# Start-up of the expert pipeline: constant and grid loads issued from the sync queue, first slot's layer 1 placed ahead of the second slot's transpose

A Trainium2 kernel in raw Bass, reviewed for correctness before it was run.

## The reference

~~~python
import numpy as np
import jax
import jax.numpy as jnp
def _softmax(x, axis=-1):
    return jax.nn.softmax(x, axis=axis)
def _gelu(x):
    return jax.nn.gelu(x, approximate=True)
def _silu(x):
    return jax.nn.silu(x)
def _sigmoid(x):
    return jax.nn.sigmoid(x)
def _layernorm(x, axis=-1, eps=1e-05):
    m = jnp.mean(x, axis=axis, keepdims=True)
    v = jnp.var(x, axis=axis, keepdims=True)
    return (x - m) / jnp.sqrt(v + eps)
def _scatter_add(tgt, idx, src, axis=0):
    return tgt.at[idx].add(src)
def _segment_sum(src, seg, n):
    return jax.ops.segment_sum(src, seg, n)
kernel_name = 'mk_cond_seq_d2_seqx_r4_0108dc'
def setup_inputs(seed: int=0):
    np.random.seed(seed)
    _w = jnp.asarray
    def _rec_inputs():
        import jax
        import jax.numpy as jnp
        _rk = jax.random.key(seed)
        x = -0.0002928 + 1 * jax.random.normal(jax.random.fold_in(_rk, 1), (8, 256, 256), jnp.float32)
        _lenS = 256 - jax.random.randint(jax.random.fold_in(_rk, 7), (8,), 0, max(1, 256 // 4) + 1, jnp.int32)
        _lenS2 = 256 - jax.random.randint(jax.random.fold_in(_rk, 8), (8,), 0, max(1, 256 // 4) + 1, jnp.int32)
        itok_B_6_14 = jax.random.randint(jax.random.fold_in(_rk, 11), (8,), 6, 15, jnp.int32)
        condB_dt = jax.random.uniform(jax.random.fold_in(_rk, 12), (8,), jnp.float32, 0.0, 0.981965)
        return (x, itok_B_6_14, condB_dt)
    x, itok_B_6_14, condB_dt = _rec_inputs()
    def _L0_cond_setup():
        import jax, jax.numpy as jnp
        import numpy as np
        D = 256
        E = 8
        FF = 1024
        TOPK = 2
        S = 32
        SE = 64
        SH = 128
        B, T = (2, 512)
        def _forward(x, subject_ids, ln_g, ln_b, subj_emb, hyp_w1, hyp_b1, hyp_w2, hyp_b2, sty_w1, sty_b1, sty_w2, sty_b2, router_w, exp_w1, exp_b1, exp_w2, exp_b2):
            mu = x.mean(-1, keepdims=True)
            var = x.var(-1, keepdims=True)
            h = (x - mu) * jax.lax.rsqrt(var + 1e-05) * ln_g + ln_b
            m_t = h.mean(1, keepdims=True)
            v_t = h.var(1, keepdims=True)
            h_norm = (h - m_t) * jax.lax.rsqrt(v_t + 1e-08)
            se = subj_emb[subject_ids]
            hyp = jax.nn.relu(se @ hyp_w1 + hyp_b1) @ hyp_w2 + hyp_b2
            sty = jax.nn.relu(hyp @ sty_w1 + sty_b1) @ sty_w2 + sty_b2
            gamma, beta = jnp.split(sty, 2, axis=-1)
            gamma = jax.nn.softplus(gamma) + 1e-08
            h = h_norm * gamma[:, None, :] + beta[:, None, :]
            h_flat = h.reshape(-1, D)
            probs = jax.nn.softmax(h_flat @ router_w, axis=-1)
            gates, idx = jax.lax.top_k(probs, TOPK)
            gates = gates / gates.sum(-1, keepdims=True)
            N = h_flat.shape[0]
            combine = jnp.zeros((N, E), h_flat.dtype).at[jnp.arange(N)[:, None], idx].add(gates)
            hid = jax.nn.relu(jnp.einsum('nd,edf->nef', h_flat, exp_w1) + exp_b1)
            eout = jnp.einsum('nef,efd->ned', hid, exp_w2) + exp_b2
            y = jnp.einsum('ned,ne->nd', eout, combine)
            return x + y.reshape(x.shape)
        key = jax.random.key(seed)
        ks = jax.random.split(key, 16)
        n = lambda k, sh, s=0.02: jax.random.normal(k, sh, dtype=jnp.float32) * s
        return {'x': jax.random.normal(ks[0], (B, T, D), dtype=jnp.float32), 'subject_ids': jax.random.randint(ks[1], (B,), 0, S), 'ln_g': jnp.ones((D,), jnp.float32), 'ln_b': jnp.zeros((D,), jnp.float32), 'subj_emb': n(ks[2], (S, SE)), 'hyp_w1': n(ks[3], (SE, SH), 1.0 / np.sqrt(SE)), 'hyp_b1': jnp.zeros((SH,), jnp.float32), 'hyp_w2': n(ks[4], (SH, SH), 1.0 / np.sqrt(SH)), 'hyp_b2': jnp.zeros((SH,), jnp.float32), 'sty_w1': n(ks[5], (SH, SH // 2), 1.0 / np.sqrt(SH)), 'sty_b1': jnp.zeros((SH // 2,), jnp.float32), 'sty_w2': n(ks[6], (SH // 2, 2 * D), 1.0 / np.sqrt(SH // 2)), 'sty_b2': jnp.zeros((2 * D,), jnp.float32), 'router_w': n(ks[7], (D, E), 1.0 / np.sqrt(D)), 'exp_w1': n(ks[8], (E, D, FF), 1.0 / np.sqrt(D)), 'exp_b1': jnp.zeros((E, FF), jnp.float32), 'exp_w2': n(ks[9], (E, FF, D), 1.0 / np.sqrt(FF)), 'exp_b2': jnp.zeros((E, D), jnp.float32)}
    _L0_cond_all = _L0_cond_setup()
    _L0_cond_in = {k: v for k, v in _L0_cond_all.items() if k in ('ln_g', 'ln_b', 'subj_emb', 'hyp_w1', 'hyp_b1', 'hyp_w2', 'hyp_b2', 'sty_w1', 'sty_b1', 'sty_w2', 'sty_b2', 'router_w', 'exp_w1', 'exp_b1', 'exp_w2', 'exp_b2')}
    del _L0_cond_all
    def _L1_cond_setup():
        import jax, jax.numpy as jnp
        import numpy as np
        B, NX, NY = (16, 256, 256)
        def _grad(f, axis):
            fm = jnp.moveaxis(f, axis, -1)
            g = (jnp.roll(fm, -1, -1) - jnp.roll(fm, 1, -1)) * 0.5
            g0 = (-3.0 * fm[..., 0] + 4.0 * fm[..., 1] - fm[..., 2]) * 0.5
            gN = (3.0 * fm[..., -1] - 4.0 * fm[..., -2] + fm[..., -3]) * 0.5
            g = g.at[..., 0].set(g0).at[..., -1].set(gN)
            return jnp.moveaxis(g, -1, axis)
        def _grad2(f, axis):
            fm = jnp.moveaxis(f, axis, -1)
            g = jnp.roll(fm, -1, -1) - 2.0 * fm + jnp.roll(fm, 1, -1)
            g0 = 2.0 * fm[..., 0] - 5.0 * fm[..., 1] + 4.0 * fm[..., 2] - fm[..., 3]
            gN = 2.0 * fm[..., -1] - 5.0 * fm[..., -2] + 4.0 * fm[..., -3] - fm[..., -4]
            g = g.at[..., 0].set(g0).at[..., -1].set(gN)
            return jnp.moveaxis(g, -1, axis)
        key = jax.random.key(seed)
        k1, k2, k3, k4 = jax.random.split(key, 4)
        f = jax.random.uniform(k1, (B, NX, NY), dtype=jnp.float32)
        A_grid = jax.random.normal(k2, (2, NX, NY), dtype=jnp.float32)
        B_grid = jax.random.uniform(k3, (3, NX, NY), dtype=jnp.float32)
        dt = jax.random.uniform(k4, (B,), dtype=jnp.float32)
        return {'f': f, 'A_grid': A_grid, 'B_grid': B_grid, 'dt': dt}
    _L1_cond_all = _L1_cond_setup()
    _L1_cond_in = {k: v for k, v in _L1_cond_all.items() if k in ('A_grid', 'B_grid')}
    del _L1_cond_all
    return {'x': x, 'itok_B_6_14': itok_B_6_14, 'condB_dt': condB_dt, 'L0_cond_ln_g': _L0_cond_in['ln_g'], 'L0_cond_ln_b': _L0_cond_in['ln_b'], 'L0_cond_subj_emb': _L0_cond_in['subj_emb'], 'L0_cond_hyp_w1': _L0_cond_in['hyp_w1'], 'L0_cond_hyp_b1': _L0_cond_in['hyp_b1'], 'L0_cond_hyp_w2': _L0_cond_in['hyp_w2'], 'L0_cond_hyp_b2': _L0_cond_in['hyp_b2'], 'L0_cond_sty_w1': _L0_cond_in['sty_w1'], 'L0_cond_sty_b1': _L0_cond_in['sty_b1'], 'L0_cond_sty_w2': _L0_cond_in['sty_w2'], 'L0_cond_sty_b2': _L0_cond_in['sty_b2'], 'L0_cond_router_w': _L0_cond_in['router_w'], 'L0_cond_exp_w1': _L0_cond_in['exp_w1'], 'L0_cond_exp_b1': _L0_cond_in['exp_b1'], 'L0_cond_exp_w2': _L0_cond_in['exp_w2'], 'L0_cond_exp_b2': _L0_cond_in['exp_b2'], 'L1_cond_A_grid': _L1_cond_in['A_grid'], 'L1_cond_B_grid': _L1_cond_in['B_grid']}
def reference(x, itok_B_6_14, condB_dt, L0_cond_ln_g, L0_cond_ln_b, L0_cond_subj_emb, L0_cond_hyp_w1, L0_cond_hyp_b1, L0_cond_hyp_w2, L0_cond_hyp_b2, L0_cond_sty_w1, L0_cond_sty_b1, L0_cond_sty_w2, L0_cond_sty_b2, L0_cond_router_w, L0_cond_exp_w1, L0_cond_exp_b1, L0_cond_exp_w2, L0_cond_exp_b2, L1_cond_A_grid, L1_cond_B_grid):
    import jax
    import jax.numpy as jnp
    def _L0_cond_ref(x, subject_ids, ln_g, ln_b, subj_emb, hyp_w1, hyp_b1, hyp_w2, hyp_b2, sty_w1, sty_b1, sty_w2, sty_b2, router_w, exp_w1, exp_b1, exp_w2, exp_b2):
        import jax, jax.numpy as jnp
        import numpy as np
        D = 256
        E = 8
        FF = 1024
        TOPK = 2
        S = 32
        SE = 64
        SH = 128
        B, T = (2, 512)
        def _forward(x, subject_ids, ln_g, ln_b, subj_emb, hyp_w1, hyp_b1, hyp_w2, hyp_b2, sty_w1, sty_b1, sty_w2, sty_b2, router_w, exp_w1, exp_b1, exp_w2, exp_b2):
            mu = x.mean(-1, keepdims=True)
            var = x.var(-1, keepdims=True)
            h = (x - mu) * jax.lax.rsqrt(var + 1e-05) * ln_g + ln_b
            m_t = h.mean(1, keepdims=True)
            v_t = h.var(1, keepdims=True)
            h_norm = (h - m_t) * jax.lax.rsqrt(v_t + 1e-08)
            se = subj_emb[subject_ids]
            hyp = jax.nn.relu(se @ hyp_w1 + hyp_b1) @ hyp_w2 + hyp_b2
            sty = jax.nn.relu(hyp @ sty_w1 + sty_b1) @ sty_w2 + sty_b2
            gamma, beta = jnp.split(sty, 2, axis=-1)
            gamma = jax.nn.softplus(gamma) + 1e-08
            h = h_norm * gamma[:, None, :] + beta[:, None, :]
            h_flat = h.reshape(-1, D)
            probs = jax.nn.softmax(h_flat @ router_w, axis=-1)
            gates, idx = jax.lax.top_k(probs, TOPK)
            gates = gates / gates.sum(-1, keepdims=True)
            N = h_flat.shape[0]
            combine = jnp.zeros((N, E), h_flat.dtype).at[jnp.arange(N)[:, None], idx].add(gates)
            hid = jax.nn.relu(jnp.einsum('nd,edf->nef', h_flat, exp_w1) + exp_b1)
            eout = jnp.einsum('nef,efd->ned', hid, exp_w2) + exp_b2
            y = jnp.einsum('ned,ne->nd', eout, combine)
            return x + y.reshape(x.shape)
        return _forward(x, subject_ids, ln_g, ln_b, subj_emb, hyp_w1, hyp_b1, hyp_w2, hyp_b2, sty_w1, sty_b1, sty_w2, sty_b2, router_w, exp_w1, exp_b1, exp_w2, exp_b2)
    def _L1_cond_ref(f, A_grid, B_grid, dt):
        import jax, jax.numpy as jnp
        import numpy as np
        B, NX, NY = (16, 256, 256)
        def _grad(f, axis):
            fm = jnp.moveaxis(f, axis, -1)
            g = (jnp.roll(fm, -1, -1) - jnp.roll(fm, 1, -1)) * 0.5
            g0 = (-3.0 * fm[..., 0] + 4.0 * fm[..., 1] - fm[..., 2]) * 0.5
            gN = (3.0 * fm[..., -1] - 4.0 * fm[..., -2] + fm[..., -3]) * 0.5
            g = g.at[..., 0].set(g0).at[..., -1].set(gN)
            return jnp.moveaxis(g, -1, axis)
        def _grad2(f, axis):
            fm = jnp.moveaxis(f, axis, -1)
            g = jnp.roll(fm, -1, -1) - 2.0 * fm + jnp.roll(fm, 1, -1)
            g0 = 2.0 * fm[..., 0] - 5.0 * fm[..., 1] + 4.0 * fm[..., 2] - fm[..., 3]
            gN = 2.0 * fm[..., -1] - 5.0 * fm[..., -2] + 4.0 * fm[..., -3] - fm[..., -4]
            g = g.at[..., 0].set(g0).at[..., -1].set(gN)
            return jnp.moveaxis(g, -1, axis)
        Af = A_grid[None] * f[:, None]
        Bf = B_grid[None] * f[:, None]
        gradv_Af = _grad(Af[:, 0], 1) + _grad(Af[:, 1], 2)
        gradvv_Bf = _grad2(Bf[:, 0], 1) + _grad2(Bf[:, 1], 2) + _grad(_grad(Bf[:, 2], 2), 1) + _grad(_grad(Bf[:, 2], 1), 2)
        df = -gradv_Af + gradvv_Bf * 0.5
        f_new = f + df * dt[:, None, None]
        return jnp.maximum(f_new, 0.0)
    x = _L0_cond_ref(x, itok_B_6_14, L0_cond_ln_g, L0_cond_ln_b, L0_cond_subj_emb, L0_cond_hyp_w1, L0_cond_hyp_b1, L0_cond_hyp_w2, L0_cond_hyp_b2, L0_cond_sty_w1, L0_cond_sty_b1, L0_cond_sty_w2, L0_cond_sty_b2, L0_cond_router_w, L0_cond_exp_w1, L0_cond_exp_b1, L0_cond_exp_w2, L0_cond_exp_b2)
    x = _L1_cond_ref(x, L1_cond_A_grid, L1_cond_B_grid, condB_dt)
    return x
_drawn_inputs = setup_inputs
def setup_inputs(seed=0):
    import zlib
    import numpy as np
    out = dict(_drawn_inputs(seed))
    spreads = {'L0_cond_ln_g': (1.0, 0.2),
     'L0_cond_ln_b': (0.0, 0.1),
     'L0_cond_hyp_b1': (0.0, 0.1),
     'L0_cond_hyp_b2': (0.0, 0.1),
     'L0_cond_sty_b1': (0.0, 0.1),
     'L0_cond_sty_b2': (0.0, 0.1),
     'L0_cond_exp_b1': (0.0, 0.1),
     'L0_cond_exp_b2': (0.0, 0.1)}
    factors = {}
    for name, (base, spread) in spreads.items():
        noise = np.random.default_rng([zlib.crc32(name.encode()), seed]).standard_normal(out[name].shape)
        drawn = base * np.exp(spread * noise) if base else spread * noise
        out[name] = jnp.asarray(drawn.astype(out[name].dtype))
    for name, factor in factors.items():
        out[name] = (out[name] * factor).astype(out[name].dtype)
    return out
~~~

## The kernel before

This version passed the check below.

Parts that the change does not touch are left out, as marked.

~~~python
from contextlib import ExitStack
import numpy as np
import concourse.bass as bass
from concourse import mybir
ALU = mybir.AluOpType
ACT = mybir.ActivationFunctionType
F32 = mybir.dt.float32
F32R = mybir.dt.float32r
BF16 = mybir.dt.bfloat16
I32 = mybir.dt.int32
AX_X = mybir.AxisListType.X
P = 128
NB, T, D = 8, 256, 256
N = NB * T
NJ = N // P
KD = D // P
E, FF, TOPK = 8, 1024, 2
S_SUB, SE, SH = 32, 64, 128
FB = FF // P
ST = 256
TB = ST // P
NS = N * TOPK // ST + E - 1
NC = NS * TB
BANKS = FB // 2
EMPTY = 8192.0
C_IDENT = 0
C_PART = C_IDENT + P
C_BEFORE = C_PART + 2
C_EXPERT = C_BEFORE + P
C_SLOT = C_EXPERT + NJ * E
C_FRONT = C_SLOT + NS * E
C_D1 = C_FRONT
C_D2 = C_D1 + KD * T
C_EDGE = C_D2 + KD * T
C_ALL = C_EDGE + 24
# ... lines 36 to 45 left out
def constants():
# ... lines 47 to 50 left out
    c[:, C_EXPERT:C_EXPERT + NJ * E] = np.tile(np.arange(E), NJ)
# ... lines 52 to 63 left out
SMALL = {}
# ... lines 65 to 69 left out
SMALL_ALL = sum(v[1] for v in SMALL.values())
# ... lines 71 to 80 left out
def moe_then_stencil(nc, x, ids, dt, exp_w1, exp_b1, exp_w2, exp_b2, a_grid, b_grid, small, consts, out):
    h_rows = nc.dram_tensor("h_rows", (N, D), F32, kind="Internal").ap()
    y_rows = nc.dram_tensor("y_rows", (TOPK * N, D), F32, kind="Internal").ap()
    ctx = ExitStack()
    with ctx:
        def sb(name, shape, dt_=F32):
            return ctx.enter_context(nc.sbuf_tensor(name, shape, dt_))
        def sem(name):
            return ctx.enter_context(nc.semaphore(name))
        psum = ctx.enter_context(nc.psum_tensor("psum", [P, 8, 512], F32))
# ... lines 91 to 108 left out
        with ExitStack() as phase:
            def own(name, shape, dt_=F32):
                return phase.enter_context(nc.sbuf_tensor(name, shape, dt_))
            raw_a = own("raw_a", [P, 2, 2048])
            raw_b = own("raw_b", [P, 2, 2048])
            w_split = own("w_split", [P, 2, 2, 2, 2048], F32R)
            hid = own("hid", [P, 2, 2, FB, ST], F32R)
            relu = own("relu", [P, 2, 2, ST])
            slot_h = own("slot_h", [P, 2, 2, KD, ST], F32R)
            gathered = own("gathered", [P, 2, TB, D])
            y_sb = own("y_sb", [P, 2, TB, D])
            b1_cur = own("b1_cur", [P, 2, FB])
            src_cur = own("src_cur", [P, 2, TB], I32)
            dst_cur = own("dst_cur", [P, 2, TB], I32)
        w1_raw = [raw_a[:, i, :] for i in range(2)]
        w2_raw = [raw_b[:, i, :] for i in range(2)]
        with ExitStack() as phase:
            def own(name, shape, dt_=F32):
                return phase.enter_context(nc.sbuf_tensor(name, shape, dt_))
# ... lines 128 to 205 left out
        with ExitStack() as phase:
            def own(name, shape, dt_=F32):
                return phase.enter_context(nc.sbuf_tensor(name, shape, dt_))
# ... lines 209 to 215 left out
        sty_in = sem("sty_in")
        exp_in = sem("exp_in")
        grid_in = sem("grid_in")
        chain = sem("chain")
        half_set = sem("half_set")
# ... lines 221 to 254 left out
        src_ok, dst_ok = sem("src_ok"), sem("dst_ok")
        rows_in = [sem(f"rows_in{i}") for i in range(2)]
        y_out = [sem(f"y_out{i}") for i in range(2)]
        y_in = [[sem(f"y{c}_in{i}") for i in range(2)] for c in range(TOPK)]
# ... lines 259 to 265 left out
        x_tok = x.rearrange("b (q p) d -> p (b q) d", p=P)
        out_tok = out.rearrange("b (q p) d -> p (b q) d", p=P)
        h_rows_tok = h_rows.rearrange("(j p) d -> p j d", p=P)
        y_rows_tok = y_rows.rearrange("(c j p) d -> c p j d", c=TOPK, p=P)
        w1_of = exp_w1.rearrange("e (k p) f -> p e k f", p=P)
        w2_of = exp_w2.rearrange("e (p b) d -> p e (b d)", b=FB)
        block = ctx.enter_context(nc.Block())
        NPAIR = NB // 2
        LOOP = range(1, (NS - 1) // 2)
        assert NS % 2 == 1
        STYLE = 5
        CHUNK = 8
        LATE = NB // 2
        def rows_taken(b):
            return (htok_ok, b + 1) if b < LATE else (htok_late, b + 1 - LATE)
        JOINED = (2, 3)
        def kept(g):
            return (t_gf0, 1) if g == 0 else (t_gf, g)
        @block.sync
        def _(sp):
            for i in range(4):
                sp.dma_start(x_sb[:, 4 * i:4 * i + 4, :], x_tok[:, 4 * i:4 * i + 4, :]).then_inc(x_in[i], 16)
                if i == 0:
                    sp.dma_start(small_sb[:, :], small).then_inc(sty_in, 16)
            for b in range(NB):
                sp.wait_ge(*rows_taken(b))
                for j in range(2 * b, 2 * b + 2):
                    sp.dma_start(h_rows_tok[:, j, :].rearrange("p (k n) -> p k n", k=KD),
                                 h_tok[:, j, :, 0:P]).then_inc(hrows_out, 16)
            def weights(s, par):
                e = sp.value_load(e_idx[0:1, bass.DynSlice(s, 1)], min_val=0, max_val=E - 1)
                sp.wait_ge(w1_hi, s - 1)
                sp.wait_ge(w1_lo, s - 1)
                sp.dma_start(w1_raw[par].rearrange("p (k f) -> p k f", k=KD),
                             w1_of[:, bass.DynSlice(e, 1), :, :].rearrange("p e k f -> p (e k) f")
                             ).then_inc(w1_in[par], 16)
                sp.wait_ge(w2_hi, s - 1)
                sp.wait_ge(w2_lo, s - 1)
                sp.dma_start(w2_raw[par], w2_of[:, bass.DynSlice(e, 1), :].rearrange("p e n -> p (e n)")
                             ).then_inc(w2_in[par], 16)
            sp.wait_ge(e_ok, 1)
            sp.wait_ge(back_t, NB)
            first_e = [sp.value_load(e_idx[0:1, s:s + 1], min_val=0, max_val=E - 1) for s in range(2)]
            for s in range(2):
                sp.dma_start(w1_raw[s].rearrange("p (k f) -> p k f", k=KD),
                             w1_of[:, bass.DynSlice(first_e[s], 1), :, :].rearrange("p e k f -> p (e k) f")
                             ).then_inc(w1_in[s], 16)
            sp.wait_ge(rows_in[0], 32)
            for s in range(2):
                sp.dma_start(w2_raw[s], w2_of[:, bass.DynSlice(first_e[s], 1), :].rearrange("p e n -> p (e n)")
# ... lines 316 to 347 left out
        def _(act):
            def load(dst, src, s):
                act.dma_start(dst, src).then_inc(s, 16)
            load(id_i[:, :], ids.rearrange("(a b) -> a b", a=1).partition_broadcast(S_SUB), sty_in)
            load(cst[:, 0:C_BEFORE], consts[:, 0:C_BEFORE], ident_in)
            load(cst[:, C_BEFORE:C_FRONT], consts[:, C_BEFORE:C_FRONT], cst_in)
            act.wait_ge(half_set, 1)
            act.activation(warm[:, :], half[:, :], ACT.Copy)
# ... lines 356 to 382 left out
            def rows(b):
                act.wait_ge(back_t, b + 1)
                at = 6 if b % 2 == 0 else 2
                act.activation(h_tok[:, 2 * b:2 * b + 2, :, :],
                               psum[:, at:at + 2, 0:KD * (P + E)].rearrange("p j (k n) -> p j k n", k=KD),
                               ACT.Copy).then_inc(htok_ok, 1)
            for i in range(NB + 4):
                if 3 <= i < NB + 3:
                    styled(i - 3)
                if i == 0:
                    act.wait_ge(sty_in, 32)
                if i < NB:
                    front(i)
                if i == 0:
                    for n in range(STYLE):
                        style(n)
                    act.wait_ge(sty_act, 5)
                    act.activation(gabs[:, :, :], sty[:, 0:KD, :], ACT.Abs).then_inc(sty_act, 1)
                    act.wait_ge(sty_act, 6)
                    act.activation(gexp[:, :, :], gabs[:, :, :], ACT.Exp, scale=-1.0).then_inc(sty_act, 1)
                    act.wait_ge(sty_act, 7)
                    act.activation(gln[:, :, :], gexp[:, :, :], ACT.Ln, bias=ones8[:, 0:1]).then_inc(sty_act, 1)
                if 0 <= i - 4 < LATE:
                    rows(i - 4)
                if i == 4:
                    load(cst[:, C_FRONT:C_ALL], consts[:, C_FRONT:C_ALL], grid_in)
                    load(b1_all[:, :, :], exp_b1.rearrange("e (p b) -> p e b", b=FB), exp_in)
                    load(b2_all[:, :, :], exp_b2.rearrange("(a e) d -> a e d", a=1).partition_broadcast(P), exp_in)
                    load(grid[:, 0:2, :, :], a_grid.rearrange("g (q p) d -> p g q d", p=P), grid_in)
                    load(grid[:, 2:5, :, :], b_grid.rearrange("g (q p) d -> p g q d", p=P), grid_in)
                    load(dt_b[:, :], dt.rearrange("(a b) -> a b", a=1).partition_broadcast(P), grid_in)
            act.wait_ge(gap_ok, 1)
            act.activation(e2[:, :], gap[:, :], ACT.Exp).then_inc(e2_ok, 1)
            act.wait_ge(ohcol_ok, 1)
            act.activation(tok[:, 0, :, :], oh_col[:, :, :], ACT.Copy,
                           scale=cst[:, C_PART + 1:C_PART + 2]).then_inc(tok0_ok, 1)
            def split_w1(s, par, landed, first=False):
                act.wait_ge(w1_in[par], landed)
                if not first:
                    act.wait_ge(l1_done, BANKS * (s - 1))
                act.activation(w_split[:, 0, par, 0, :].rearrange("p (k b f) -> p k b f", k=KD, b=FB),
                               w1_raw[par].rearrange("p (k f b) -> p k b f", k=KD, b=FB),
                               ACT.Copy).then_inc(w1_hi, 1)
            def split_w2(s, par, landed, first=False):
                act.wait_ge(w2_in[par], landed)
                if not first:
                    act.wait_ge(l2_done, s - 1)
                act.activation(w_split[:, 1, par, 0, :], w2_raw[par], ACT.Copy).then_inc(w2_hi, 1)
            def split_h(s, par, first=False, bank=6):
                act.wait_ge(tr_done, s + 1)
                if not first:
                    act.wait_ge(l1_done, BANKS * (s - 1))
                act.activation(slot_h[:, par, 0, :, :], banks[bank].rearrange("p (k n) -> p k n", k=KD),
                               ACT.Copy).then_inc(h_hi, 1)
            def step(s, par, landed, begin=BANKS, last_slot=False):
                e = act.value_load(e_idx[0:1, bass.DynSlice(s, 1)], min_val=0, max_val=E - 1)
                act.activation(b1_cur[:, par, :],
                               b1_all[:, bass.DynSlice(e, 1), :].rearrange("p e b -> p (e b)"),
                               ACT.Copy).then_inc(b1_ok, 1)
                act.wait_ge(b1_ok, s + 1)
                if not last_slot and begin > 0:
                    split_w1(s + 1, 1 - par, landed + 16 * par)
                if begin == 0:
                    split_w2(s, par, landed, first=True)
                for bank in range(BANKS):
                    act.wait_ge(l1_done, BANKS * s + bank + 1)
                    if begin > 0 or bank >= 2:
                        act.wait_ge(hid_lo, BANKS * s + bank - 1)
                    for i in range(2):
                        blk = 2 * bank + i
                        last = act.activation(relu[:, bank % 2, i, :], banks[bank][:, ST * i:ST * i + ST],
                                              ACT.Relu, bias=b1_cur[:, par, blk:blk + 1])
                    last.then_inc(relu_ok, 1)
                if not last_slot and begin > 0:
                    split_h(s + 1, 1 - par)
                if begin > 0:
                    split_w2(s, par, landed, first=begin < 2)
            act.wait_ge(exp_in, 32)
            act.wait_ge(e_ok, 1)
            split_w1(0, 0, 16, first=True)
            split_w1(1, 1, 16, first=True)
            split_h(0, 0, first=True)
            split_h(1, 1, first=True, bank=7)
            step(0, 0, 16, begin=0)
            step(1, 1, 16, begin=1)
            with act.Fori(1, LOOP.stop) as m:
                for par in range(2):
                    step(2 * m + par, par, 16 * m + 16)
            step(NS - 1, 0, 16 * ((NS - 1) // 2) + 16, last_slot=True)
            def relu_out(g):
                act.wait_ge(t_mm, g + 1)
                if g >= 2:
                    act.wait_ge(out_dma[g % 2], 16 * (g // 2))
                act.activation(OUT[g % 2].rearrange("p (i q d) -> p q i d", i=2, q=2),
                               psum[:, 2 * g:2 * g + 2, :].rearrange("p q (i d) -> p q i d", i=2),
                               ACT.Relu).then_inc(t_relu, 1)
            act.wait_ge(grids_ok, 1)
            act.wait_ge(l2_done, NS)
            act.wait_ge(y_ok, NS)
            def keep(g):
                if g >= 2:
                    act.wait_ge(*kept(g - 2))
                for i in range(2):
                    last = act.activation(GG[g % 2][:, 512 * i:512 * i + 512],
                                          grid[:, 3, :, :].rearrange("p q d -> p (q d)"), ACT.Identity,
                                          bias=ones8[:, 0:1], scale=dt_n[:, 2 * g + i:2 * g + i + 1])
                last.then_inc(t_keep, 1)
# ... lines 490 to 497 left out
            for g in range(NPAIR):
# ... lines 499 to 501 left out
                for i in range(2):
                    if g == 0 and i == 0:
                        act.wait_ge(t_first, 1)
                    else:
                        act.wait_ge(t_f, g + 1)
                    last = act.activation(FD[g % 2][:, 512 * i:512 * i + 512], FV[g % 2][:, 512 * i:512 * i + 512],
                                          ACT.Copy, scale=dt_b[:, 2 * g + i:2 * g + i + 1])
                last.then_inc(t_fd, 1)
                if g < NPAIR - 1:
# ... lines 511 to 522 left out
        def _(pool):
            pool.memset(half[:, :], -0.5).then_inc(half_set, 1)
            pool.wait_ge(half_set, 1)
            def number(out, pattern):
                pool.iota(out, pattern=pattern, base=0, channel_multiplier=0,
                          allow_small_or_imprecise_dtypes=True).then_inc(iota_ok, 1)
            for i in range(NB + 3):
                if i < NB:
# ... lines 531 to 540 left out
            def gather(s, par, ring):
# ... lines 542 to 545 left out
                for t in range(TB):
                    pool.indirect_dma_start(
                        out=gathered[:, par, t, :], out_offset=None, in_=h_rows,
                        in_offset=bass.IndirectOffsetOnAxis(ap=src_cur[:, par, t:t + 1], axis=0),
                    ).then_inc(rows_in[par], 16)
            def scatter(s, par, halves=False):
                pool.wait_ge(y_half if halves else y_ok, 1 if halves else s + 1)
                pool.wait_ge(dst_ok, s + 1)
                pool.sem_inc(pool_go, 1)
                for t in range(TB):
                    if halves and t == 1:
                        pool.wait_ge(y_ok, s + 1)
                    pool.indirect_dma_start(
# ... lines 559 to 561 left out
            def high(s, par, ring):
                for bank in range(BANKS):
                    pool.wait_ge(relu_ok, BANKS * s + bank + 1)
                    if ring and bank == 0:
                        pool.wait_ge(l2_done, s - 1)
                    pool.sem_inc(pool_go, 1)
                    pool.tensor_scalar(hid[:, par, 0, 2 * bank:2 * bank + 2, :], relu[:, bank % 2, :, :],
                                       1.0, 0.0, ALU.mult, ALU.add).then_inc(hid_hi, 1)
            pool.wait_ge(hrows_out, 16 * NJ)
            gather(0, 0, False)
            gather(1, 1, False)
            for s in range(2):
                gather(s + 2, s, True)
                high(s, s, False)
            with pool.Fori(1, LOOP.stop) as m:
                for par in range(2):
                    s = 2 * m + par
                    gather(s + 2, par, True)
                    high(s, par, True)
                    scatter(s - 2, par)
            high(NS - 1, 0, True)
            scatter(NS - 3, 0)
            scatter(NS - 2, 1)
            scatter(NS - 1, 0, halves=True)
            for g in range(NPAIR):
                par = g % 2
# ... lines 588 to 594 left out
                pool.wait_ge(t_fd, g + 1)
                for dst, by, done in ((U2, grid[:, 2:3, :, :].rearrange("p a q d -> p a (q d)"), t_u2),
                                      (PP, gr[:, 0:1, :], t_p), (PQ, gr[:, 1:2, :], t_q)):
                    if g == NPAIR - 1 and done is t_q:
                        continue
                    pool.tensor_tensor(dst[par].rearrange("p (i n) -> p i n", i=2), by.broadcast_to([P, 2, 512]), f,
                                       ALU.mult).then_inc(done, 1)
        @block.tensor
        def _(pe):
            def style(i):
                if i == 0:
                    pe.wait_ge(sty_in, 32)
                    pe.wait_ge(sty_dve, 1)
                    last = pe.matmul(banks[1][0:SE, 0:NB], emb[:, :], oh_s[:, :], start=True, stop=True)
                else:
                    pe.wait_ge(sty_act, i)
                if i == 1:
                    last = pe.matmul(banks[1][:, 8:8 + NB], hw1[:, :], se_t[:, :], start=True, stop=True)
                elif i == 2:
                    last = pe.matmul(banks[1][:, 16:16 + NB], hw2[:, :], hy1[:, :], start=True, stop=True)
                elif i == 3:
                    last = pe.matmul(banks[1][0:SH // 2, 24:24 + NB], sw1[:, :], hy2[:, :], start=True, stop=True)
                elif i == 4:
                    for c in range(4):
                        last = pe.matmul(banks[1][:, 32 + 8 * c:40 + 8 * c], sw2[:, P * c:P * c + P], sy1[:, :],
                                         start=True, stop=True)
                last.then_inc(sty_pe, 1)
            pe.wait_ge(ident_in, 16)
# ... lines 623 to 631 left out
            def back(b):
# ... lines 633 to 635 left out
                for q in range(2):
                    for k in range(KD):
                        at = (P + E) * k
                        last = pe.matmul(banks[(6 if b % 2 == 0 else 2) + q][:, at:at + P + E],
                                         hT[:, k, T * b + P * q:T * b + P * q + P], eye_rw[:, k, :],
                                         start=True, stop=True)
                last.then_inc(back_t, 1)
            for i in range(NB + 3):
# ... lines 644 to 653 left out
            rank = banks[2][:, 0:NJ * E]
            pe.matmul(rank, before_bf[:, :], m_bf[:, :, :].rearrange("p j e -> p (j e)"), start=True, stop=False)
            for d in range(1, NJ):
                pe.matmul(rank[:, E * d:NJ * E], ones_bf[:, :],
# ... lines 658 to 663 left out
            for t in range(TOPK * NJ):
                if t % CHUNK == 0:
                    pe.wait_ge(ohrow_ok, t // CHUNK + 1)
                for part in range(2):
                    last = pe.matmul(banks[1][:, 128:128 + NC], oh_row[:, :, t], tok[:, part, :, t],
                                     start=(t == 0 and part == 0), stop=(t == TOPK * NJ - 1 and part == 1))
            last.then_inc(perm_mm, 1)
            def turn(s, par, mr, first=False, bank=6):
                pe.wait_ge(rows_in[par], mr)
                if not first:
                    pe.wait_ge(h_hi, s)
                    pe.wait_ge(h_lo, s)
                for k in range(KD):
                    for t in range(TB):
                        last = pe.transpose(banks[bank][:, ST * k + P * t:ST * k + P * t + P],
                                            gathered[:, par, t, P * k:P * k + P], ident)
                last.then_inc(tr_done, 1)
            PARTS = ((0, 0), (0, 1), (1, 0))
            def layer1(s, par, first=False):
                pe.wait_ge(w1_hi, s + 1)
                pe.wait_ge(w1_lo, s + 1)
                pe.wait_ge(h_hi, s + 1)
                pe.wait_ge(h_lo, s + 1)
                for blk in range(FB):
                    bank = blk // 2
                    if blk % 2 == 0 and not first:
                        pe.wait_ge(relu_ok, BANKS * s + bank - 3)
                    n = 0
                    for k in range(KD):
                        for w, h in PARTS:
                            at = (k * FB + blk) * P
                            last = pe.matmul(banks[bank][:, ST * (blk % 2):ST * (blk % 2) + ST],
                                             w_split[:, 0, par, w, at:at + P], slot_h[:, par, h, k, :],
                                             start=(n == 0), stop=(n == 3 * KD - 1))
                            n += 1
                    if blk % 2:
                        last.then_inc(l1_done, 1)
            def layer2(s, par, ring, halves=False):
                pe.wait_ge(w2_hi, s + 1)
                pe.wait_ge(w2_lo, s + 1)
                pe.wait_ge(hid_lo, BANKS * (s + 1))
                if ring:
                    pe.wait_ge(y_ok, s - 1)
                for t in range(TB):
                    bank = 4 + par
                    if halves and t == 1:
                        pe.wait_ge(y_ok, s)
                        bank = 5 - par
                    n = 0
                    for blk in range(FB):
                        for h, w in PARTS:
                            last = pe.matmul(banks[bank][:, D * t:D * t + D],
                                             hid[:, par, h, blk, P * t:P * t + P],
                                             w_split[:, 1, par, w, D * blk:D * blk + D],
                                             start=(n == 0), stop=(n == 3 * FB - 1))
                            n += 1
                    if halves and t == 0:
                        last.then_inc(l2_half, 1)
                last.then_inc(l2_done, 1)
            turn(0, 0, 32, first=True)
            turn(1, 1, 32, first=True, bank=7)
            layer1(0, 0, first=True)
            layer1(1, 1)
            turn(2, 0, 64)
            layer2(0, 0, False)
            layer1(2, 0)
            turn(3, 1, 64)
            layer2(1, 1, False)
            with pe.Fori(1, LOOP.stop) as m:
                layer1(2 * m + 1, 1)
                turn(2 * m + 2, 0, 32 * m + 64)
                layer2(2 * m, 0, True)
                layer1(2 * m + 2, 0)
                turn(2 * m + 3, 1, 32 * m + 64)
                layer2(2 * m + 1, 1, True)
            layer2(NS - 1, 0, True, halves=True)
            def rows_mm(g, q, w, v, k, start=False, stop=False):
                v = v.rearrange("p (i q d) -> p q i d", i=2, q=2)
                return pe.matmul(banks[2 * g + q].rearrange("p (i d) -> p i d", i=2), w, v[:, k, :, :],
                                 start=start, stop=stop)
            def along_rows(g, col, u, start=False):
                for q in range(2):
                    for k in range(2):
                        at = col + T * k + P * q
                        rows_mm(g, q, cst[:, at:at + P], u[g % 2], k, start=start and k == 0)
            for g in range(NPAIR + 1):
                if g >= 1:
                    pe.wait_ge(t_s, g)
                    for q in range(2):
                        last = rows_mm(g - 1, q, ident, SM[(g - 1) % 2], q, stop=True)
                        if g == NPAIR or q == 1:
                            last.then_inc(t_mm, 1)
                if g < NPAIR:
                    if g not in JOINED:
                        pe.wait_ge(*kept(g))
                        for q in range(2):
                            rows_mm(g, q, ident, GF[g % 2], q, start=True)
                    pe.wait_ge(t_u2, g + 1)
                    along_rows(g, C_D2, U2, start=g in JOINED)
# ... lines 763 to 765 left out
        def _(dve):
# ... lines 767 to 774 left out
            link(dve.memset(ones8[:, :], 1.0))
            def front(i, tokens=True, channels=True):
                chan, aff = i - 3, i - 4
                do_tok = tokens and i < NB
                do_chan, do_aff = channels and 0 <= chan < NB, channels and 0 <= aff < NB
                if do_tok:
                    if i % 2 == 0:
# ... lines 782 to 784 left out
                b = i - 1
                if tokens and 0 <= b < NB:
                    dve.wait_ge(rs1_ok, b + 1)
                    if b >= 2:
# ... lines 789 to 826 left out
            for i in range(NB + 6):
                if i == 2:
                    dve.wait_ge(sty_in, 32)
                    dve.wait_ge(ident_in, 16)
                    link(dve.tensor_copy(id_f[:, :], id_i[:, :]))
                    dve.tensor_scalar(oh_s[:, :], id_f[:, :], cst[0:S_SUB, C_PART:C_PART + 1], None,
                                      ALU.is_equal).then_inc(sty_dve, 1)
                if i == 2:
# ... lines 835 to 843 left out
                if i == NB:
                    dve.wait_ge(cst_in, 16)
                    dve.memset(ones_bf[:, :], 1.0)
                    dve.tensor_copy(before_bf[:, :], cst[:, C_BEFORE:C_BEFORE + P])
                front(i, tokens=(i != 4))
                if LATE <= i - 6 < NB:
                    late_rows(i - 6)
            dve.wait_ge(htok_ok, LATE)
            link(dve.tensor_tensor(lg[:, :, :], h_tok[:, :, 0, P:P + E], h_tok[:, :, 1, P:P + E], ALU.add))
            expert = cst[:, C_EXPERT:C_EXPERT + NJ * E].rearrange("p (j e) -> p j e", e=E)
            def spread(v):
                return v.rearrange("p (j a) -> p j a", a=1).broadcast_to([P, NJ, E])
            for c, src in enumerate((lg, lg2)):
                link(dve.tensor_reduce(mx[:, c, :], src[:, :, :], AX_X, ALU.max))
                link(dve.tensor_tensor(eq[:, :, :], src[:, :, :], spread(mx[:, c, :]), ALU.is_equal))
                link(dve.scalar_tensor_tensor(out=cand[:, :, :], in0=eq[:, :, :], scalar=-2.0 * E, in1=expert,
                                              op0=ALU.mult, op1=ALU.add))
# ... lines 861 to 877 left out
            chained(dve.tensor_tensor(e_cmp[:, :, :],
                                      t_off[0:1, :].rearrange("p (a e) -> p a e", a=1).broadcast_to([1, NS, E]),
                                      cst[0:1, C_SLOT:C_SLOT + NS * E].rearrange("p (s e) -> p s e", e=E), ALU.is_le))
            link(dve.tensor_scalar(base[:, :], t_off[:, :], float(ST), None, ALU.mult))
            chained(dve.tensor_reduce(e_sum[:, :], e_cmp[:, :, :], AX_X, ALU.add))
# ... lines 883 to 894 left out
            TC = TOPK * NJ
# ... lines 896 to 919 left out
            def source(s, par, ring):
                dve.wait_ge(rows_in[par], ring)
                dve.tensor_copy(src_cur[:, par, :], src_i[:, bass.DynSlice(TB * s, TB)]).then_inc(src_ok, 1)
            def low_w1(s, par):
                dve.wait_ge(w1_hi, s + 1)
                dve.tensor_tensor(w_split[:, 0, par, 1, :].rearrange("p (k b f) -> p (k b) f", k=KD, b=FB)
                                  .rearrange("p (k b) f -> p k b f", k=KD),
                                  w1_raw[par].rearrange("p (k f b) -> p k b f", k=KD, b=FB),
                                  w_split[:, 0, par, 0, :].rearrange("p (k b f) -> p k b f", k=KD, b=FB).bitcast(F32),
                                  ALU.subtract).then_inc(w1_lo, 1)
            def low_w2(s, par):
                dve.wait_ge(w2_hi, s + 1)
                dve.tensor_tensor(w_split[:, 1, par, 1, :], w2_raw[par], w_split[:, 1, par, 0, :].bitcast(F32),
                                  ALU.subtract).then_inc(w2_lo, 1)
            def low_h(s, par, bank=6):
                dve.wait_ge(h_hi, s + 1)
                dve.tensor_tensor(slot_h[:, par, 1, :, :], banks[bank].rearrange("p (k n) -> p k n", k=KD),
                                  slot_h[:, par, 0, :, :].bitcast(F32), ALU.subtract).then_inc(h_lo, 1)
            def low_hid(s, par):
                for bank in range(BANKS):
                    dve.wait_ge(hid_hi, BANKS * s + bank + 1)
                    dve.tensor_tensor(hid[:, par, 1, 2 * bank:2 * bank + 2, :], relu[:, bank % 2, :, :],
                                      hid[:, par, 0, 2 * bank:2 * bank + 2, :].bitcast(F32),
                                      ALU.subtract).then_inc(hid_lo, 1)
            def finish(s, par, ring, halves=False):
                e = dve.value_load(e_idx[0:1, bass.DynSlice(s, 1)], min_val=0, max_val=E - 1)
                if ring is not None:
                    dve.wait_ge(y_out[par], ring)
                dve.tensor_copy(dst_cur[:, par, :], dst_i[:, bass.DynSlice(TB * s, TB)]).then_inc(dst_ok, 1)
                y = banks[4 + par].rearrange("p (t d) -> p t d", t=TB)
                if halves:
                    dve.wait_ge(l2_half, 1)
                    dve.tensor_tensor(y_sb[:, par, 0:1, :], y[:, 0:1, :], b2_all[:, bass.DynSlice(e, 1), :],
                                      ALU.add).then_inc(y_half, 1)
                    y, t0 = banks[5 - par].rearrange("p (t d) -> p t d", t=TB)[:, 1:TB, :], 1
                else:
                    t0 = 0
                dve.wait_ge(l2_done, s + 1)
                dve.tensor_tensor(y_sb[:, par, t0:TB, :], y,
                                  b2_all[:, bass.DynSlice(e, 1), :].broadcast_to([P, TB - t0, D]),
                                  ALU.add).then_inc(y_ok, 1)
            low_w1(0, 0)
            low_h(0, 0)
            low_w1(1, 1)
            low_h(1, 1, bank=7)
            dve.wait_ge(exp_in, 32)
            def dve_step(s, par, gathered_by, scattered_by, first=False, turned=False):
                source(s + 2, par, gathered_by)
                if not first:
                    finish(s - 2, par, scattered_by)
                if turned:
                    low_w2(s, par)
                    low_hid(s, par)
                else:
                    low_w1(s + 1, 1 - par)
                    low_hid(s, par)
                    low_h(s + 1, 1 - par)
                    low_w2(s, par)
            for s in range(4):
                dve_step(s, s % 2, 32 * (s // 2) + 32, None, first=s < 2, turned=s == 0)
            with dve.Fori(2, LOOP.stop) as m:
                for par in range(2):
                    dve_step(2 * m + par, par, 32 * m + 32, 32 * m - 32)
            dve.wait_ge(grid_in, 64)
            A0, A1, B0, B1, B2 = (grid[:, n, :, :].rearrange("p q d -> p (q d)") for n in range(5))
            dve.tensor_scalar(dt_n[:, :], dt_b[:, :], -1.0, None, ALU.mult)
            dve.tensor_tensor(gr[:, 0, :], B1, A1, ALU.subtract)
            dve.tensor_tensor(gr[:, 1, :], B1, A1, ALU.add)
            ew = cst[:, C_EDGE:C_EDGE + 24].rearrange("p (n c) -> p n c", n=3)
            for at, cols in ((slice(0, 4), slice(0, 4)), (slice(4, 8), slice(D - 4, D))):
                for n, gi, dst in ((0, 3, edge_w[:, 0, 0:KD, at]), (1, 1, edge_t[:, :, at]),
                                   (2, 4, edge_w[:, 1, 0:KD, at])):
                    last = dve.tensor_tensor(dst, grid[:, gi, :, cols], ew[:, n:n + 1, at].broadcast_to([P, KD, 4]),
                                             ALU.mult)
            link(last)
# ... lines 995 to 1002 left out
            finish(NS - 2, 1, 32 * (last_round - 1))
            finish(NS - 1, 0, 32 * last_round, halves=True)
            dve.wait_ge(grids_ok, 1)
            def edge_cols(v):
                ends = v.rearrange("p r (s c) -> p r s c", c=4)
                return ends[:, :, 0:D // 4:D // 4 - 1, :]
            def add_up(g):
# ... lines 1010 to 1019 left out
                else:
                    for i in range(2):
                        for c, y, dst in ((0, Y1, F0), (1, Y2, FV)):
                            dve.wait_ge(y_first[c][i], 16)
                            for j in range(2 * i, 2 * i + 2):
                                at = slice(D * j, D * j + D)
                                last = dve.scalar_tensor_tensor(
                                    out=dst[0][:, at], in0=y[0][:, at], scalar=gates[:, c, j:j + 1],
                                    in1=x_sb[:, j, :] if c == 0 else F0[0][:, at], op0=ALU.mult, op1=ALU.add)
                            if c == 0:
# ... lines 1030 to 1081 left out
_INS = ['x', 'itok_B_6_14', 'condB_dt', 'L0_cond_exp_w1', 'L0_cond_exp_b1', 'L0_cond_exp_w2', 'L0_cond_exp_b2',
        'L1_cond_A_grid', 'L1_cond_B_grid']
def kernel(**inputs):
# ... lines 1085 to 1089 left out
    for name, a in {**given, "small": pack(inputs), "constants": constants()}.items():
        arrays[f"in_{name}_dram"] = a
        args.append(nc.dram_tensor(f"in_{name}_dram", a.shape, mybir.dt.from_np(a.dtype), kind="ExternalInput").ap())
    args.append(nc.dram_tensor("out_0_dram", (NB, T, D), F32, kind="ExternalOutput").ap())
# ... lines 1094 to 1097 left out
~~~

## The change

The change shortens the start of the expert phase. Slot 0's first layer no longer waits for slot 1's gathered rows: the tensor engine runs `layer1(0, 0, first=True)` right after `turn(0, 0, ...)`, and slot 1's transpose and its high split on the scalar engine follow during slot 0's ReLU step. The constant, bias and grid loads move from the scalar queue to the start of the sync queue, so the scalar engine spends no issue time on them. The vector engine waits for each slot's gather before its large subtractions, so they do not overlap descriptor generation on GPSIMD.

~~~diff
--- before.py
+++ after.py
@@ -286,8 +286,16 @@
             for i in range(4):
                 sp.dma_start(x_sb[:, 4 * i:4 * i + 4, :], x_tok[:, 4 * i:4 * i + 4, :]).then_inc(x_in[i], 16)
                 if i == 0:
                     sp.dma_start(small_sb[:, :], small).then_inc(sty_in, 16)
+            def load(dst, src, s):
+                sp.dma_start(dst, src).then_inc(s, 16)
+            load(cst[:, C_FRONT:C_ALL], consts[:, C_FRONT:C_ALL], grid_in)
+            load(b1_all[:, :, :], exp_b1.rearrange("e (p b) -> p e b", b=FB), exp_in)
+            load(b2_all[:, :, :], exp_b2.rearrange("(a e) d -> a e d", a=1).partition_broadcast(P), exp_in)
+            load(grid[:, 0:2, :, :], a_grid.rearrange("g (q p) d -> p g q d", p=P), grid_in)
+            load(grid[:, 2:5, :, :], b_grid.rearrange("g (q p) d -> p g q d", p=P), grid_in)
+            load(dt_b[:, :], dt.rearrange("(a b) -> a b", a=1).partition_broadcast(P), grid_in)
             for b in range(NB):
                 sp.wait_ge(*rows_taken(b))
                 for j in range(2 * b, 2 * b + 2):
                     sp.dma_start(h_rows_tok[:, j, :].rearrange("p (k n) -> p k n", k=KD),
@@ -403,15 +411,8 @@
                     act.wait_ge(sty_act, 7)
                     act.activation(gln[:, :, :], gexp[:, :, :], ACT.Ln, bias=ones8[:, 0:1]).then_inc(sty_act, 1)
                 if 0 <= i - 4 < LATE:
                     rows(i - 4)
-                if i == 4:
-                    load(cst[:, C_FRONT:C_ALL], consts[:, C_FRONT:C_ALL], grid_in)
-                    load(b1_all[:, :, :], exp_b1.rearrange("e (p b) -> p e b", b=FB), exp_in)
-                    load(b2_all[:, :, :], exp_b2.rearrange("(a e) d -> a e d", a=1).partition_broadcast(P), exp_in)
-                    load(grid[:, 0:2, :, :], a_grid.rearrange("g (q p) d -> p g q d", p=P), grid_in)
-                    load(grid[:, 2:5, :, :], b_grid.rearrange("g (q p) d -> p g q d", p=P), grid_in)
-                    load(dt_b[:, :], dt.rearrange("(a b) -> a b", a=1).partition_broadcast(P), grid_in)
             act.wait_ge(gap_ok, 1)
             act.activation(e2[:, :], gap[:, :], ACT.Exp).then_inc(e2_ok, 1)
             act.wait_ge(ohcol_ok, 1)
             act.activation(tok[:, 0, :, :], oh_col[:, :, :], ACT.Copy,
@@ -447,8 +448,10 @@
                 for bank in range(BANKS):
                     act.wait_ge(l1_done, BANKS * s + bank + 1)
                     if begin > 0 or bank >= 2:
                         act.wait_ge(hid_lo, BANKS * s + bank - 1)
+                    if begin == 0 and bank == 2:
+                        split_h(1, 1, first=True, bank=7)
                     for i in range(2):
                         blk = 2 * bank + i
                         last = act.activation(relu[:, bank % 2, i, :], banks[bank][:, ST * i:ST * i + ST],
                                               ACT.Relu, bias=b1_cur[:, par, blk:blk + 1])
@@ -461,9 +464,8 @@
             act.wait_ge(e_ok, 1)
             split_w1(0, 0, 16, first=True)
             split_w1(1, 1, 16, first=True)
             split_h(0, 0, first=True)
-            split_h(1, 1, first=True, bank=7)
             step(0, 0, 16, begin=0)
             step(1, 1, 16, begin=1)
             with act.Fori(1, LOOP.stop) as m:
                 for par in range(2):
@@ -720,10 +722,10 @@
                     if halves and t == 0:
                         last.then_inc(l2_half, 1)
                 last.then_inc(l2_done, 1)
             turn(0, 0, 32, first=True)
+            layer1(0, 0, first=True)
             turn(1, 1, 32, first=True, bank=7)
-            layer1(0, 0, first=True)
             layer1(1, 1)
             turn(2, 0, 64)
             layer2(0, 0, False)
             layer1(2, 0)
@@ -957,10 +959,12 @@
                 dve.wait_ge(l2_done, s + 1)
                 dve.tensor_tensor(y_sb[:, par, t0:TB, :], y,
                                   b2_all[:, bass.DynSlice(e, 1), :].broadcast_to([P, TB - t0, D]),
                                   ALU.add).then_inc(y_ok, 1)
+            dve.wait_ge(rows_in[0], 32)
             low_w1(0, 0)
             low_h(0, 0)
+            dve.wait_ge(rows_in[1], 32)
             low_w1(1, 1)
             low_h(1, 1, bank=7)
             dve.wait_ge(exp_in, 32)
             def dve_step(s, par, gathered_by, scattered_by, first=False, turned=False):
~~~

## The check

The check is the build for the chip, then a run in the instruction-level simulator with its race detector on. The run must end, and the outputs must be finite and agree with the reference within bounds. The ways it can end:

A. it passes
B. a data race: two accesses to the same memory (SBUF, PSUM or DRAM) that nothing orders, a PSUM bank conflict among them
C. a semaphore race: a wait that different increments can meet, or an increment or clear that is not ordered with a wait and can change what the wait sees
D. deadlock or hang: instructions wait on each other for ever, whether the build finds the cycle, the simulator stops, or the run times out
E. NaN or inf turns up in an output or on the way
F. wrong values: finite, but they differ from the reference by more than the check allows
G. a read of memory that was never written or still holds another tile's data, or an access out of bounds
H. the build refuses the kernel: no space, an operand or instruction that the hardware rules do not allow, or a check of the builder such as low-precision accumulation
I. the chip stops the program with an error

## The review, before the run

**Order of waits between ScalarE and VectorE (least trusted).** `split_h(1, 1, first=True, bank=7)` used to run before `step(0, 0, 16, begin=0)`. It now sits inside that step, at `bank == 2`, after two waits.

ScalarE, with `BANKS = FB // 2 = 4`:
- `split_w1(0)`, `split_w1(1)` and `split_h(0)` run, so `h_hi` = 1.
- In step 0, `b1_cur` is copied and `split_w2(0)` runs. SP's w2 load needs only `rows_in[0] >= 32`.
- Bank 0 and bank 1 need `l1_done` >= 1 and 2 and have no `hid_lo` wait. `relu_ok` reaches 2.
- Bank 2 has `l1_done >= 3`, which is met. Then `act.wait_ge(hid_lo, BANKS * s + bank - 1)` asks for `hid_lo >= 1`. Only after that comes the new `split_h(1, 1, ...)`, which would raise `h_hi` to 2.

VectorE, in program order:
- `low_w1(0, 0)` needs `w1_hi >= 1` and `low_h(0, 0)` needs `h_hi >= 1`; both are met.
- `rows_in[1] >= 32` and then `low_w1(1, 1)` are met.
- `low_h(1, 1, bank=7)` begins with `dve.wait_ge(h_hi, s + 1)`, so it needs `h_hi >= 2`.
- `dve_step(0, ..., turned=True)` holds the first `low_hid`, the only shown code that increments `hid_lo`. It comes after `low_h(1, 1)`.

So ScalarE holds `h_hi` at 1 until `hid_lo` is 1, and VectorE holds `hid_lo` at 0 until `h_hi` is 2. Each engine runs its stream in order (the Trainium skill, "PSUM — Partial Sum Buffer", calls their queues strict FIFO), so neither can step past its wait.

**Can another path break the cycle?** No.
- PE finishes `layer1(0)` and `turn(1, 1)`, so `tr_done` = 2 and `l1_done` = 4. It then stops in `layer1(1, 1)` at `h_hi >= 2`.
- Pool runs `gather(2, 0, True)` before `high(0, ...)`. The row indices for that gather come from `source(2, ...)` on VectorE, which is behind the stuck `low_h`. Even `hid_hi` therefore stays at 0.
- Every count is a fixed Python integer in this unrolled part, so the outcome does not depend on timing. The old order had no cycle, because `h_hi` reached 2 before the first `hid_lo` wait.

**PE reorder, taken alone.** `layer1(0, 0, first=True)` has no `relu_ok` wait and writes banks 0 to 3. It waits for `w1_lo`, `h_hi` and `h_lo` >= 1, so VectorE's earlier PSUM reads of the ranking and permutation come before it. `turn(1)` writes bank 7, which layer 1 does not touch. `turn(1)` depends on nothing from ScalarE's step 0, so PE is not part of the cycle's cause.

**Added VectorE waits.** The `rows_in[0]` and `rows_in[1]` waits for 32 are each met by two indirect DMAs of 16. Those come from `gather(0)` and `gather(1)`, which precede everything that needs later VectorE work. They are safe.

**Moved loads.** `grid_in` still gets 4 × 16 = 64, matching `dve.wait_ge(grid_in, 64)`. `exp_in` still gets 2 × 16 = 32, matching both waits. The `cst` column ranges are disjoint from the other two constant loads.

The destinations are all read after the front phase, so they appear to be permanent tensors. Their allocation is among the lines left out. If one shared space with a front-phase buffer, the earlier load could race, which leaves a small chance for B.

**Numerics, shapes and dtypes.** The arithmetic, access patterns and dtypes are unchanged. `split_h(1, 1, bank=7)` and `low_h(1, 1, bank=7)` still agree on the bank.

Moving `split_h(1, 1)` ahead of the bank-2 `hid_lo` wait, or VectorE's `low_h(1, 1)` behind `low_hid(0)` together with `source(2)`, would be the sort of repair needed.

Chances: A 2%, B 3%, C 1%, D 92%, E 0.5%, F 0.5%, G 0.5%, H 0.5%, I 0%.

Forecast: D.

## The result

The version deadlocked.

~~~text
DeadlockException: Deadlock detected!
simulate(): machine quiescent with 6 timeline(s) still parked — deadlock:
  core 0 I-1189: parked on SemWait { wait: SyncWait { sync_type: semaphore, id: 147, ant_name: Some("h_hi"), wait_mode: sem_ge_imm, wait_value: Some(2), wait_reg: None }, receive_overhead_ns: 12 }
  core 0 I-151: parked on SemWait { wait: SyncWait { sync_type: semaphore, id: 146, ant_name: Some("w2_lo"), wait_mode: sem_ge_reg, wait_value: None, wait_reg: Some("SP_tmp_140") }, receive_overhead_ns: 0 }
  core 0 I-2100: parked on SemWait { wait: SyncWait { sync_type: semaphore, id: 147, ant_name: Some("h_hi"), wait_mode: sem_ge_imm, wait_value: Some(2), wait_reg: None }, receive_overhead_ns: 7 }
  core 0 I-2102: parked on DeviceAcquire { device: Engine { engine: DVE, component: WAIT_STAGE }, role: OTHER, parts: DeviceParts { mask: 65535, mode: 0 } }
  core 0 I-349: parked on SemWait { wait: SyncWait { sync_type: semaphore, id: 153, ant_name: Some("hid_lo"), wait_mode: sem_ge_imm, wait_value: Some(1), wait_reg: None }, receive_overhead_ns: 4 }
  core 0 I-702: parked on SemWait { wait: SyncWait { sync_type: semaphore, id: 160, ant_name: Some("src_ok"), wait_mode: sem_ge_imm, wait_value: Some(3), wait_reg: None }, receive_overhead_ns: 8 }
  Core 0: DVE waits for ACT, ACT waits for DVE.
  The program has branches, so an instruction said to be still to come may never run.
  Core 0: DVE is stuck at I-2100 (TensorTensor, kernel.py:938): h_hi (Sem147) is 1 and must be >= 2. ACT I-350 (Activation, kernel.py:436) would add 1, but comes 1 instruction after I-349, where ACT is stuck; 3 more instructions would add to it.
  Core 0: ACT is stuck at I-349 (EventSemaphore, just before kernel.py:436): hid_lo (Sem153) is 0 and must be >= 1. DVE I-2107 (TensorTensor, kernel.py:943) would add 1, but comes 4 instructions after I-2100, where DVE is stuck; 27 more instructions would add to it.
  Core 0: PL is stuck at I-702 (EventSemaphore, just before kernel.py:549): src_ok (Sem160) is 2 and must be >= 3. DVE I-2103 (TensorCopy, kernel.py:924) would add 1, but comes 2 instructions after I-2100, where DVE is stuck; 5 more instructions would add to it.
  Core 0: PE is stuck at I-1189 (EventSemaphore, just before kernel.py:697): h_hi (Sem147) is 1 and must be >= 2. ACT I-350 (Activation, kernel.py:436) would add 1, but comes 1 instruction after I-349, where ACT is stuck; 3 more instructions would add to it.
[cut]
~~~

## The repair

A later version passed the same check. Against the failing version:

~~~diff
--- before.py
+++ after.py
@@ -440,23 +440,23 @@
                 act.activation(b1_cur[:, par, :],
                                b1_all[:, bass.DynSlice(e, 1), :].rearrange("p e b -> p (e b)"),
                                ACT.Copy).then_inc(b1_ok, 1)
                 act.wait_ge(b1_ok, s + 1)
                 if not last_slot and begin > 0:
                     split_w1(s + 1, 1 - par, landed + 16 * par)
                 if begin == 0:
                     split_w2(s, par, landed, first=True)
                 for bank in range(BANKS):
+                    if begin == 0 and bank == 2:
+                        split_h(1, 1, first=True, bank=7)
                     act.wait_ge(l1_done, BANKS * s + bank + 1)
                     if begin > 0 or bank >= 2:
                         act.wait_ge(hid_lo, BANKS * s + bank - 1)
-                    if begin == 0 and bank == 2:
-                        split_h(1, 1, first=True, bank=7)
                     for i in range(2):
                         blk = 2 * bank + i
                         last = act.activation(relu[:, bank % 2, i, :], banks[bank][:, ST * i:ST * i + ST],
                                               ACT.Relu, bias=b1_cur[:, par, blk:blk + 1])
                     last.then_inc(relu_ok, 1)
                 if not last_slot and begin > 0:
                     split_h(s + 1, 1 - par)
                 if begin > 0:
                     split_w2(s, par, landed, first=begin < 2)
~~~

## Which parts matter

Each of these was run through the same check:

- only the part of the repair at lines 449 to 449 (from `act.wait_ge(l1_done, BANKS * s + bank + 1)`) of the failing version: failed with a data race ("RaceCondition: Single-core race (core 0) / WRITE(slot_h) without proper synchronization with prior op READ(slot_h) which is PE instruction #245, but this WRITE is only synchronized with PE instructions through #224. / Prior Instruction I-1213 :  PE Matmult out=[dt.float32@psum_set+768:[[4096, 128], [1, 256]]] in=[dt.float32r@slot_h_set+1024:[[2048, 128], [1, 256]], dt.float32r@w_split_set+6528:[[16384, 128], [1, 128]]] start_tensor_calc=False stop_tensor_calc=False tile_size=(128, 128) tile_position=(0, 0) ")
- only the part of the repair at lines 452 to 453 (from `if begin == 0 and bank == 2:`) of the failing version: deadlocked, as before

## Why

**The fault.** ScalarE and VectorE each wait for an increment that the other has placed after its own wait.

On ScalarE, in `step(0, 0, 16, begin=0)`, the code order at `bank == 2` is:
- `act.wait_ge(l1_done, BANKS * s + bank + 1)`, which asks for 3.
- `act.wait_ge(hid_lo, BANKS * s + bank - 1)`, which asks for 4·0 + 2 − 1 = 1.
- `split_h(1, 1, first=True, bank=7)`, which raises `h_hi` from 1 to 2.

On VectorE, the code order is:
- `low_h(1, 1, bank=7)`, which opens with `dve.wait_ge(h_hi, s + 1)` and so asks for 2.
- `dve_step(0, ...)`, where `source` runs first and `low_hid` later makes the first increments of `hid_lo`.

ScalarE is therefore held at `hid_lo` >= 1 with the second `h_hi` increment behind it. VectorE is held at `h_hi` >= 2 with the first `hid_lo` increment behind it. The tool reports this pair: `DVE waits for ACT, ACT waits for DVE`, with `h_hi` at 1 and `hid_lo` at 0.

The other engines are held by the same pair:
- PE has finished `layer1(0, 0, first=True)` and `turn(1, 1, ...)`. It stops at the `h_hi` wait of `layer1(1, 1)`, which asks for 2.
- Pool needs `src_ok` >= 3 for its third gather. That increment is in `source(2, ...)`, behind VectorE's stuck `low_h`.
- SP waits for `w2_lo`, whose first increment is in `low_w2`, also behind it.

In the version before, `split_h(1, 1, ...)` stood ahead of `step(0, ...)`, so `h_hi` reached 2 before any `hid_lo` wait.

**The repair.** It adds the call at the top of the bank-2 trip, before both waits, and deletes the old call. `split_h(1, 1)` then waits only for `tr_done` >= 2. PE supplies that after `layer1(0)` and `turn(1)`, neither of which needs `hid_lo`. VectorE can then pass `low_h(1, 1)` and reach `source(2)` and `low_hid(0)`. This removes the cycle itself.

The runs of parts show that both halves are needed:
- **Deletion alone** deadlocks as before. The next `h_hi` increment is then in `split_h(2, 0)` near the end of `step(1, ...)`, still behind the `hid_lo` wait.
- **Insertion alone** leaves two calls and ends in a race on `slot_h`. The read in the message starts at 1024. Each buffer half is 2·2·256 = 1024 elements, so this is the high part of `slot_h[:, 1]`, read by a matmul in `layer1`. The second call waits inside `split_h` only for `tr_done` >= 2, and the waits ahead of it ask for `l1_done` >= 3 and `hid_lo` >= 1, so none orders its write after that matmul. The `l1_done` wait that `first=True` skips would not help: for slot 1 it asks for 4·(1 − 1) = 0. Of the calls that write this region, `split_h(3, 1)` does wait for `l1_done` >= 8, which leaves the duplicate as the writer.

Moving the call above the `l1_done` wait as well as the `hid_lo` wait does not matter for the cycle. `layer1(0)` comes before `turn(1)` on PE, so `l1_done` is already 4 when `tr_done` is 2. A call between the two waits should also do (not run).

**Not involved.** The repair keeps the loads moved to SP, the PE reorder and the two `rows_in` waits on VectorE, and that version passed.

**Not settled.** No run shows whether leaving `split_h(1, 1)` ahead of `step(0, ...)` with the new PE order would pass; the printed waits show no cycle there. It is also not shown whether the extra `h_hi` increment of the insertion-alone run would have done further harm.

## On a chip

It would hang on a chip too, because the waits are part of the program and each engine would stop at a count that only the other can raise; no chip run is shown. This rests on the code, and on the Trainium skill's "PSUM — Partial Sum Buffer", which calls the ScalarE and VectorE queues strict FIFO, and "Debugging Trainium Hangs", which lists unsatisfiable semaphore waits as a cause of hangs.

## The review in hindsight

The review was right in both letter and cause. The deciding step was writing ScalarE and VectorE out in code order with real counts: "ScalarE holds `h_hi` at 1 until `hid_lo` is 1, and VectorE holds `hid_lo` at 0 until `h_hi` is 2." The tool reports the same two waits and values.

It then looked for another engine that could break the cycle and named PE at `h_hi >= 2` and Pool behind `source(2, ...)`. Both are in the tool's list. SP's stop at `w2_lo` was not mentioned, which changes nothing.

Its first suggested repair, moving the call ahead of the bank-2 `hid_lo` wait, is what the passing version does. Its second suggestion, moving `low_h(1, 1)` behind `low_hid(0)`, was not run. Its small reserve for a race from the earlier loads did not come about: the repaired version keeps those loads and passed.

## What to carry to other kernels

When a call that increments a semaphore is moved later on one engine, list every wait it now stands behind. For each of those, find the increment on the other engine and check that it does not sit behind a wait for the moved call. When the call is moved back, remove the old copy in the same edit: here the duplicate wrote a buffer with no wait that ordered the write after a matmul's read of it.
